# A change to a kernel

A Trainium2 kernel in Tile for eight cores. Each change is traced through the code before it is run; then its result is given, and at the end why.

## The inputs

From the reference program:

~~~python
kernel_name = 'mk_seq_postln_d1_jaxref_r8_557d6e'
~~~

The reference program's inputs, by name, type and shape, before any split over the cores:

~~~text
L0_attn_x: bfloat16 [8, 512, 128]
L0_attn_Wq: bfloat16 [128, 128]
L0_attn_Wk: bfloat16 [128, 64]
L0_attn_Wv: bfloat16 [128, 64]
L0_attn_Wo: bfloat16 [128, 128]
L0_attn_lambda_q1: bfloat16 [4]
L0_attn_lambda_k1: bfloat16 [4]
L0_attn_lambda_q2: bfloat16 [4]
L0_attn_lambda_k2: bfloat16 [4]
L0_attn_rms_w: bfloat16 [8]
L0_ffn_router_w: bfloat16 [128, 8]
L0_ffn_router_b: bfloat16 [8]
L0_ffn_w1: bfloat16 [8, 128, 1024]
L0_ffn_w2: bfloat16 [8, 512, 128]
~~~

## The kernel

This version passes the check below.

~~~python
import math
import numpy as np
import concourse.bass as bass
import concourse.tile as tile
from concourse import mybir
from concourse.kernels.custom_comms.mesh import tile_mesh_allgather_device
F32 = mybir.dt.float32
F16 = mybir.dt.float16
BF16 = mybir.dt.bfloat16
ALU = mybir.AluOpType
ACT = mybir.ActivationFunctionType
AX = mybir.AxisListType
T = 512
E = 128
LAMBDA_INIT = 0.8 - 0.6 * math.exp(-0.3 * 12)
RMS_EPS = 1e-6
LN_EPS = 1e-5
def input_shard_spec():
    return {"L0_attn_x": (("core_a", "core_b", "hbm"), None, None)}
def rope_tables():
    inv = 1.0 / 10000.0 ** (np.arange(0, 4, 2, dtype=np.float32) / 4)
    fr = np.outer(np.arange(T, dtype=np.float32), inv)
    c, s = np.cos(fr).astype(np.float32), np.sin(fr).astype(np.float32)
    ct = np.stack([c[:, 0], c[:, 1], c[:, 0], c[:, 1]])
    st = np.stack([s[:, 0], s[:, 1], -s[:, 0], -s[:, 1]])
    return np.ascontiguousarray(ct), np.ascontiguousarray(st)
I32 = mybir.dt.int32
MAGIC = float(0x5F3759DF)
def row_mask():
    p = np.arange(128)
    return ((p[:, None] % 32) // 4 == np.arange(8)[None, :]).astype(np.float32)
def quad_mask():
    p = np.arange(128) // 4
    return (p[:, None] == p[None, :]).astype(np.float32)
SAFE_SCORE = 10.9
class K:
    pass
def rsqrt_ops(k, out, x, n, tag):
    V, wp = k.V, k.wp
    y = wp.tile([128, n], F32, name="rq_y_" + tag)
    t = wp.tile([128, n], F32, name="rq_t_" + tag)
    V.tensor_scalar(out=t[:].bitcast(I32), in0=x.bitcast(I32), scalar1=1, scalar2=None, op0=ALU.logical_shift_right)
    yield
    V.tensor_scalar(out=y[:].bitcast(I32), in0=t[:].bitcast(I32), scalar1=-1.0, scalar2=MAGIC, op0=ALU.mult, op1=ALU.add)
    yield
    for it in range(2):
        V.scalar_tensor_tensor(out=t[:], in0=y[:], scalar=-0.5, in1=y[:], op0=ALU.mult, op1=ALU.mult)
        yield
        V.tensor_tensor(out=t[:], in0=t[:], in1=x, op=ALU.mult)
        yield
        V.scalar_tensor_tensor(out=out if it else y[:], in0=t[:], scalar=1.5, in1=y[:], op0=ALU.add, op1=ALU.mult)
        yield
def run(ops):
    for _ in ops:
        pass
def weave(*gens):
    gens = list(gens)
    while gens:
        for g in list(gens):
            if next(g, gens) is gens:
                gens.remove(g)
def kernel(tc, ins, outs):
    nc = tc.nc
    out = outs[0]
    with (
        tc.sbuf_pool(name="const", bufs=1) as cp,
        tc.sbuf_pool(name="work", bufs=2) as wp,
        tc.sbuf_pool(name="pt", bufs=8) as pp,
    ):
        k = K()
        k.V, k.S, k.G, k.PE = V, S, G, PE = nc.vector, nc.scalar, nc.gpsimd, nc.tensor
        k.cp, k.wp, k.nc = cp, wp, nc
        k.ins, k.out = ins, out
        load(tc, k, ins)
        k.x1 = cp.tile([128, 4, E], F32, name="x1")
        k.x1b = cp.tile([128, 4, E], BF16, name="x1b")
        k.ei = cp.tile([128, 4], F32, name="ei")
        k.es = cp.tile([128, 4], F32, name="es")
        k.oh3 = cp.tile([128, 8], F32, name="oh3")
        k.x1Tb = cp.tile([128, 128], BF16, name="x1Tb")
        k.lt = cp.tile([128, 3, 8], BF16, name="lt")
        k.ohb = cp.tile([128, 4, 8], BF16, name="ohb")
        k.ob = cp.tile([128, 4, E], BF16, name="ob")
        with tc.psum_pool(name="ps1", bufs=1) as ps1:
            with tc.psum_pool(name="scores", bufs=3) as k.scores:
                with tc.manual_schedule(engines={mybir.EngineType.PE, mybir.EngineType.DVE, mybir.EngineType.Activation}):
                    permute_weights(k)
                    project(tc, k, ps1)
                moe_constants(k)
                k.moe = Sparse(k, ps1)
                attention(tc, k, ps1, pp)
            with tc.psum_pool(name="banks", bufs=1) as k.banks:
                experts(tc, k)
            gather_out(tc, k)
def load(tc, k, ins):
    nc, cp, V, S, G = k.nc, k.cp, k.V, k.S, k.G
    ct, st = rope_tables()
    tab_d = nc.inline_tensor(np.ascontiguousarray(np.stack([ct, st], 1)), name="rope_tab")
    rm_d = nc.inline_tensor(row_mask().astype(np.float16), name="row_mask")
    S.preload_act_table(ACT.Exp)
    k.xt = xt = cp.tile([128, 4, E], BF16, name="xt")
    wq = cp.tile([128, 128], BF16, name="wq")
    wk = cp.tile([128, 64], BF16, name="wk")
    k.wv = wv = cp.tile([128, 64], BF16, name="wv")
    wo = cp.tile([128, 128], BF16, name="wo")
    k.tab = cp.tile([128, 2, T], F32, name="tab")
    k.rmask = cp.tile([128, 8], F16, name="rmask")
    x_v = ins["L0_attn_x"][0].rearrange("(j p) e -> p j e", p=128)
    nc.sync.dma_start(out=xt[:], in_=x_v)
    nc.scalar.dma_start(out=wk[:], in_=ins["L0_attn_Wk"][:, :])
    nc.scalar.dma_start(out=wq[:], in_=ins["L0_attn_Wq"][:, :])
    for lo, hi in ((0, 128), (128, 512)):
        nc.sync.dma_start(out=k.tab[:, :, lo:hi], in_=bass.AP(tab_d, lo, [[0, 32], [2 * T, 4], [T, 2], [1, hi - lo]]))
    nc.scalar.dma_start(out=k.rmask[:], in_=rm_d[:, :])
    nc.scalar.dma_start(out=wv[:], in_=ins["L0_attn_Wv"][:, :])
    nc.scalar.dma_start(out=wo[:], in_=ins["L0_attn_Wo"][:, :])
    k.idb = cp.tile([128, 128], BF16, name="idb")
    k.idf = cp.tile([128, 128], F32, name="idf")
    for t in (k.idb, k.idf):
        G.memset(t[:], 1.0)
        G.affine_select(out=t[:], in_=t[:], compare_op=ALU.is_equal, fill=0.0, base=0,
                        pattern=[[1, 128]], channel_multiplier=-1)
    k.id16 = cp.tile([128, 128], F16, name="id16")
    k.mhalf = cp.tile([128, 4], F32, name="mhalf")
    G.memset(k.mhalf[:], -0.5)
    k.iota8 = cp.tile([128, 8], F32, name="iota8")
    G.iota(k.iota8[:], pattern=[[1, 8]], base=0, channel_multiplier=0, allow_small_or_imprecise_dtypes=True)
    rw = cp.tile([128, 8], BF16, name="rw")
    k.rb = cp.tile([128, 8], BF16, name="rb")
    rms = cp.tile([128, 1], BF16, name="rms")
    lam = cp.tile([128, 4, 4], BF16, name="lam")
    for i, n in enumerate(("q1", "k1", "q2", "k2")):
        nc.sync.dma_start(out=lam[:, i, :], in_=bass.AP(ins["L0_attn_lambda_" + n], 0, [[0, 128], [1, 4]]))
    nc.sync.dma_start(out=rms[:], in_=bass.AP(ins["L0_attn_rms_w"], 0, [[0, 16], [1, 8], [1, 1]]))
    nc.sync.dma_start(out=rw[:], in_=ins["L0_ffn_router_w"][:, :])
    nc.sync.dma_start(out=k.rb[:], in_=bass.AP(ins["L0_ffn_router_b"], 0, [[0, 128], [1, 8]]))
    k.quad = cp.tile([128, 128], F16, name="quad")
    nc.sync.dma_start(out=k.quad[:], in_=nc.inline_tensor(quad_mask().astype(np.float16), name="quad_mask")[:, :])
    k.wq, k.wk = wq, wk
    k.w1 = w1 = cp.tile([128, 8, 1024], BF16, name="w1")
    k.w2 = w2 = cp.tile([128, 8, 4, 128], BF16, name="w2")
    for e in range(0, 8, 2):
        nc.sync.dma_start(out=w1[:, e:e + 2, :], in_=ins["L0_ffn_w1"][e:e + 2].rearrange("e p f -> p e f"))
    for e in range(0, 8, 4):
        nc.sync.dma_start(out=w2[:, e:e + 4], in_=ins["L0_ffn_w2"][e:e + 4].rearrange("e (k p) d -> p e k d", p=128))
    k.late = lam, wo, rms, rw
def permute_weights(k):
    cp, V, S, wq, wk = k.cp, k.V, k.S, k.wq, k.wk
    k.wqp = wqp = cp.tile([128, 2, 128], BF16, name="wqp")
    k.wkp = wkp = cp.tile([128, 2, 128], BF16, name="wkp")
    wq_v = wq[:].rearrange("p (a r1 rep i d) -> p r1 i a rep d", a=4, r1=2, rep=2, i=2)
    wk_v = wk[:].rearrange("p (a r1 i d) -> p r1 i a d", a=4, r1=2, i=2)
    for r1 in range(2):
        for dst, v, eng in ((wkp, wk_v, V.tensor_copy), (wqp, wq_v, S.copy)):
            d = dst[:, :, 64 * r1:64 * r1 + 64].rearrange("p v (i a rep d) -> p v i a rep d", i=2, a=4, rep=2)
            src = v[:, r1].unsqueeze(3).broadcast_to([128, 2, 4, 2, 4]) if dst is wkp else v[:, r1]
            eng(out=d[:, 0], in_=src)
            eng(out=d[:, 1, :, :, :, 0:2], in_=src[:, :, :, :, 2:4])
            eng(out=d[:, 1, :, :, :, 2:4], in_=src[:, :, :, :, 0:2])
def project(tc, k, ps):
    cp, wp, V, S, G, PE = k.cp, k.wp, k.V, k.S, k.G, k.PE
    xT = cp.tile([128, T], BF16, name="xT")
    kq = cp.tile([128, 2, T], F16, name="kq")
    k.qc = kq[:, 1, :]
    k.kq = kq
    k.ksm = cp.tile([128, 8, T], F16, name="ksm")
    k.vext = cp.tile([128, 4, 8, 9], F16, name="vext")
    G.memset(k.vext[:], 1.0)
    xtp = ps.tile([128, T], BF16, name="mm")
    for j in range(4):
        PE.transpose(xtp[:, 128 * j:128 * j + 128], k.xt[:, j, :], k.idb[:])
    V.tensor_copy(out=xT[:, 0:128], in_=xtp[:, 0:128])
    V.tensor_copy(out=xT[:, 128:512], in_=xtp[:, 128:512])
    for pi in range(4):
        piece(k, ps, xT, kq, pi)
        if pi == 0:
            vp = ps.tile([128, 4, 64], F32, name="pv")
            for j in range(4):
                PE.matmul(vp[:, j, :], lhsT=xT[:, 128 * j:128 * j + 128], rhs=k.wv[:], start=True, stop=True)
            S.copy(out=k.vext[:, :, :, 0:8], in_=vp[:].rearrange("p j (g d) -> p j g d", g=8))
    late_constants(k)
def late_constants(k):
    cp, V, G, S = k.cp, k.V, k.G, k.S
    lam, wo, rms, rw = k.late
    lp = cp.tile([128, 2, 4], F32, name="lp")
    lsum = cp.tile([128, 2], F32, name="lsum")
    k.nlam = cp.tile([128, 1], F32, name="nlam")
    lv = lam[:].rearrange("p (m w) d -> p m w d", m=2)
    V.tensor_tensor(out=lp[:], in0=lv[:, :, 0, :], in1=lv[:, :, 1, :], op=ALU.mult)
    V.tensor_reduce(out=lsum[:], in_=lp[:], axis=AX.X, op=ALU.add)
    k.lsum = lsum
    k.wof = cp.tile([128, 128], F32, name="wof")
    V.tensor_scalar(out=k.wof[:], in0=wo[:], scalar1=rms[:, 0:1], scalar2=None, op0=ALU.mult)
    V.tensor_scalar(out=k.wof[:], in0=k.wof[:], scalar1=1.0 - LAMBDA_INIT, scalar2=None, op0=ALU.mult)
    k.rwf = cp.tile([128, 8], F32, name="rwf")
    V.tensor_copy(out=k.rwf[:], in_=rw[:])
    V.tensor_copy(out=k.id16[:], in_=k.idb[:])
def lambda_ops(k):
    lexp = k.cp.tile([128, 2], F32, name="lexp")
    return [
        ("A", 0.0, lambda: k.S.activation(out=lexp[:], in_=k.lsum[:], func=ACT.Exp)),
        ("D", 0.0, lambda: k.V.scalar_tensor_tensor(out=k.nlam[:], in0=lexp[:, 1:2], scalar=-LAMBDA_INIT, in1=lexp[:, 0:1], op0=ALU.add, op1=ALU.subtract)),
    ]
def piece(k, ps, xT, kq, pi):
    wp, V, G, PE = k.wp, k.V, k.G, k.PE
    n = 128
    lo, hi = n * pi, n * pi + n
    pr = ps.tile([128, 2, 2, 128], F32, name="pv" if pi % 2 else "mm")
    for u, wt in enumerate((k.wkp, k.wqp)):
        for v in range(2):
            PE.matmul(pr[:, u, v, :], lhsT=wt[:, v, :], rhs=xT[:, lo:hi], start=True, stop=True)
    m = wp.tile([128, 2, 2, 128], F32, name="m")
    V.tensor_tensor(out=m[:], in0=pr[:], in1=k.tab[:, :, lo:hi].unsqueeze(1).broadcast_to([128, 2, 2, n]), op=ALU.mult)
    V.tensor_tensor(out=kq[:, :, lo:hi], in0=m[:, :, 0, :], in1=m[:, :, 1, :], op=ALU.add)
    for j0, eng in ((0, V), (4, V if pi < 2 else G)):
        eng.tensor_tensor(out=k.ksm[:, j0:j0 + 4, lo:hi], in0=kq[:, 0, lo:hi].unsqueeze(1).broadcast_to([128, 4, n]),
                          in1=k.rmask[:, j0:j0 + 4].unsqueeze(2).broadcast_to([128, 4, n]), op=ALU.mult)
def attention(tc, k, ps1, pp):
    V, S, G, PE = k.V, k.S, k.G, k.PE
    work = []
    for tb in range(4):
        chunks = []
        for rr in (0, 2):
            dg = [(j, tb) for j in range(8)]
            of = [(j, sb) for j in range(8) for sb in range(tb)]
            chunks.append([[bl[4 * i:4 * i + 4] for i in range(len(bl) // 4)] for bl in (dg, of)])
        diag = [((rr, bk), (rr + 1, bk)) for bi in range(2) for rr in (0, 2) for bk in [chunks[rr // 2][0][bi]]]
        off = [((rr, bk), (rr + 1, bk)) for bi in range(2 * tb) for rr in (0, 2) for bk in [chunks[rr // 2][1][bi]]]
        order = []
        for i in range(4):
            order.append(diag[i])
            order += off[i:i + 1]
        order += off[4:]
        n = len(order)
        work += [(tb, c, n, ch) for c, ch in enumerate(order)]
    pvs = {}
    scs, pts = {}, {}
    active = []
    def qk(i):
        tb, c, n, ch = work[i]
        sc = scs[i] = k.scores.tile([128, 2, 512], F32, name="sc")
        for u in range(4):
            for half, (r, bl) in enumerate(ch):
                j, sb = bl[u]
                PE.matmul(sc[:, half, 128 * u:128 * u + 128],
                          lhsT=k.ksm[32 * r:32 * r + 32, j, 128 * sb:128 * sb + 128],
                          rhs=k.qc[32 * r:32 * r + 32, 128 * tb:128 * tb + 128], start=True, stop=True)
    def ex(i):
        tb, c, n, ch = work[i]
        pt = pts[i] = pp.tile([128, 2, 512], F16, name="pt")
        S.activation(out=pt[:], in_=scs[i][:], func=ACT.Exp, scale=0.5)
        if ch[0][1][0][1] == tb:
            G.affine_select(out=pt[:], in_=pt[:], compare_op=ALU.is_ge, fill=0.0, base=0,
                            pattern=[[0, 8], [1, 128]], channel_multiplier=-1)
    def is_diag(i):
        tb, c, n, ch = work[i]
        return ch[0][1][0][1] == tb
    def lag(i):
        tb, c = work[i][:2]
        return (3 if is_diag(i) else 2) + (tb > 0 and c < 2)
    done = {}
    def pvm(i):
        tb, c, n, ch = work[i]
        if tb not in pvs:
            pvs[tb] = ps1.tile([128, 512], F32, name="pv")
            done[tb] = 0
        pv = pvs[tb]
        for half, (r, bl) in enumerate(ch):
            for u in range(4):
                j, sb = bl[u]
                a, rep, r1, ii = j // 2, j % 2, r // 2, r % 2
                g = 2 * a + r1
                m = (2 * g + rep) * 2 + ii
                PE.matmul(pv[:, 9 * m:9 * m + 9], lhsT=pts[i][:, half, 128 * u:128 * u + 128],
                          rhs=k.vext[:, sb, g, :], start=(done[tb] == 0),
                          stop=(done[tb] == 8 * n - 1), skip_group_check=True)
                done[tb] += 1
        if done[tb] == 8 * n:
            ops = block_ops(tc, k, ps1, tb, pv)
            if tb < 3:
                active.append([0, post(ops)])
            else:
                k.last_ops = [o for o in ops if not isinstance(o, int)]
    def steps():
        for it in list(active):
            if it[0] > 0:
                it[0] -= 1
                continue
            w = next(it[1], None)
            if w is None:
                active.remove(it)
            else:
                it[0] = w - 1
    N = len(work)
    queue = []
    active.append([4, post(lambda_ops(k))])
    active.append([7, post(guard_ops(tc, k, ps1))])
    with tc.manual_schedule(engines={mybir.EngineType.PE, mybir.EngineType.Activation}):
        qk(0)
        qk(1)
        for i in range(N + 2):
            if i < N:
                ex(i)
                queue.append(i)
            if i + 2 < N:
                qk(i + 2)
            for q in list(queue):
                if i - q >= lag(q):
                    queue.remove(q)
                    pvm(q)
            if i < N:
                steps()
        for it in active:
            run(it[1])
    with tc.If(k.safe < 128, preferred_fallthrough_block=True):
        shifted_attention(tc, k, ps1, pvs[3])
def experts(tc, k):
    with tc.manual_schedule(engines={mybir.EngineType.PE, mybir.EngineType.Activation, mybir.EngineType.DVE, mybir.EngineType.Pool}):
        silu_table = k.cp.tile([128, 1], F32, name="silu_table")
        k.S.activation(out=silu_table[:], in_=k.exl2[:, 0:1], func=ACT.Silu)
        tail(k)
def guard_ops(tc, k, ps1):
    V, PE, wp = k.V, k.PE, k.wp
    n2 = wp.tile([128, 2], F32, name="n2", bufs=1)
    sq = wp.tile([128, 2, T], F16, name="nsq", bufs=1)
    ok = wp.tile([128, 1], F16, name="okf", bufs=1)
    oki = k.cp.tile([128, 1], I32, name="oki")
    t = {}
    def norms():
        n = k.scores.tile([128, 2, 512], F32, name="sc")
        for u in range(2):
            PE.matmul(n[:, u, :], lhsT=k.quad[:], rhs=sq[:, u, :], start=True, stop=True)
        V.tensor_reduce(out=n2[:], in_=n[:], axis=AX.X, op=ALU.max)
    def count():
        t["n"] = ps1.tile([128, 512], F32, name="mm")
        PE.matmul(t["n"][:, 0:1], lhsT=k.ones16[:], rhs=ok[:], start=True, stop=True)
        V.tensor_copy(out=oki[:], in_=t["n"][:, 0:1])
    def load_flag():
        with tc.block():
            k.safe = k.nc.values_load(oki[0:1, 0:1])
    def op(fn):
        return ("D", 0.0, fn)
    return [
        op(lambda: V.tensor_tensor(out=sq[:], in0=k.kq[:], in1=k.kq[:], op=ALU.mult)), 2,
        op(norms),
        op(lambda: V.tensor_tensor(out=n2[:, 0:1], in0=n2[:, 0:1], in1=n2[:, 1:2], op=ALU.mult)),
        op(lambda: V.tensor_scalar(out=ok[:], in0=n2[:, 0:1], scalar1=4.0 * SAFE_SCORE ** 2, scalar2=None, op0=ALU.is_le)), 3,
        op(count), 6,
        op(load_flag),
    ]
def shifted_attention(tc, k, ps1, pv3):
    V, S, G, PE, wp = k.V, k.S, k.G, k.PE, k.wp
    pvx = wp.tile([128, 4, 288], F32, name="pvx", bufs=1)
    mask = wp.tile([128, 4, T], F32, name="fmask", bufs=1)
    G.memset(mask[:], 0.0)
    G.affine_select(out=mask[:], in_=mask[:], compare_op=ALU.is_ge, fill=-3e38, base=0, pattern=[[128, 4], [-1, T]], channel_multiplier=1)
    qm = wp.tile([128, 4, T], F16, name="fqm", bufs=1)
    G.memset(qm[:], 0.0)
    for r in range(4):
        G.tensor_copy(out=qm[32 * r:32 * r + 32, r, :], in_=k.qc[32 * r:32 * r + 32, :])
    with tc.For_i(0, 4) as tb, tc.For_i(0, 4) as a, tc.For_i(0, 2) as rep:
        for r in range(4):
            sc = k.scores.tile([128, 2, 512], F32, name="sc")
            PE.matmul(sc[:, 0, :], lhsT=qm[:, r, bass.ds(tb * 128, 128)],
                      rhs=k.ksm[:, bass.ds(a * 2 + rep, 1), :].rearrange("p j t -> p (j t)"), start=True, stop=True)
            s = wp.tile([128, T], F32, name="fs")
            V.scalar_tensor_tensor(out=s[:], in0=sc[:, 0, :], scalar=0.5, in1=mask[:, bass.ds(tb, 1), :].rearrange("p j t -> p (j t)"), op0=ALU.mult, op1=ALU.add)
            mx = wp.tile([128, 1], F32, name="fmx")
            V.tensor_reduce(out=mx[:], in_=s[:], axis=AX.X, op=ALU.max)
            V.tensor_scalar(out=s[:], in0=s[:], scalar1=mx[:, 0:1], scalar2=None, op0=ALU.subtract)
            p = wp.tile([128, T], F16, name="fp")
            S.activation(out=p[:], in_=s[:], func=ACT.Exp)
            pT = ps1.tile([128, T], F16, name="mm")
            for b in range(4):
                PE.transpose(pT[:, 128 * b:128 * b + 128], p[:, 128 * b:128 * b + 128], k.id16[:])
            pt = wp.tile([128, T], F16, name="fpt")
            V.tensor_copy(out=pt[:], in_=pT[:])
            for b in range(4):
                PE.matmul(sc[:, 1, 0:9], lhsT=pt[:, 128 * b:128 * b + 128],
                          rhs=k.vext[:, b, bass.ds(a * 2 + r // 2, 1), :].rearrange("p g d -> p (g d)"), start=(b == 0), stop=(b == 3))
            V.tensor_copy(out=pvx[:, bass.ds(tb, 1), bass.ds((a * 8 + rep * 2 + (4 * (r // 2) + r % 2)) * 9, 9)], in_=sc[:, 1, 0:9])
    for tb in range(3):
        run(post(block_ops(tc, k, ps1, tb, pvx[:, tb, :])))
    V.tensor_copy(out=pv3[:, 0:288], in_=pvx[:, 3, :])
class Plan:
    def __init__(self):
        self.nodes = []
    def add(self, eng, dur, fn, deps=(), more=0.0, take=None, give=None, key=None):
        self.nodes.append(dict(eng=eng, dur=dur, fn=fn, deps=list(deps), more=more, key=key, take=take, give=give, start=None, end=None))
        return len(self.nodes) - 1
    def issue(self, room, begin):
        rest = [0.0] * len(self.nodes)
        for i in reversed(range(len(self.nodes))):
            n = self.nodes[i]
            rest[i] = max(rest[i] + n["dur"], n["dur"] + n["more"])
            for d in n["deps"]:
                assert d < i
                rest[d] = max(rest[d], rest[i] + (0.2 if self.nodes[d]["eng"] != n["eng"] else 0.13 if n["eng"] in "DG" else 0.06))
        for n, r in zip(self.nodes, rest):
            n["rank"] = -r - LEAD.get(n["key"], 0.0)
        free = dict(begin)
        left = list(range(len(self.nodes)))
        ret = {r: [] for r in room}
        order = []
        while left:
            cand = {}
            for i in left:
                n = self.nodes[i]
                if any(self.nodes[d]["end"] is None for d in n["deps"]):
                    continue
                st = free[n["eng"]]
                for d in n["deps"]:
                    dn = self.nodes[d]
                    st = max(st, dn["end"] + (0.2 if dn["eng"] != n["eng"] else 0.13 if n["eng"] in "DG" else 0.06))
                if n["take"] and room[n["take"]] == 0:
                    if not ret[n["take"]]:
                        continue
                    st = max(st, min(ret[n["take"]]) + 0.2)
                cand.setdefault(n["eng"], []).append((st, n["rank"], i))
            picks = []
            for eng, c in cand.items():
                first = min(c)[0]
                rank, st, i = min((rank, st, i) for st, rank, i in c if st <= first + SLACK[eng])
                fill = [(r, s, j) for s, r, j in c if s + max(self.nodes[j]["dur"], 0.07) <= st + 0.04 and s < st]
                picks.append(min(fill) if fill else (rank, st, i))
            _, st, i = min(picks, key=lambda p: (p[1], p[0], p[2]))
            n = self.nodes[i]
            left.remove(i)
            n["start"], n["end"] = st, st + n["dur"]
            free[n["eng"]] = st + max(n["dur"], 0.07)
            if n["take"]:
                if room[n["take"]]:
                    room[n["take"]] -= 1
                else:
                    ret[n["take"]].remove(min(ret[n["take"]]))
            if n["give"]:
                ret[n["give"]].append(n["end"])
            order.append(i)
        for i in sorted(order, key=lambda i: (self.nodes[i]["start"], order.index(i))):
            self.nodes[i]["fn"]()
        return max(n["end"] for n in self.nodes)
SLACK = {"P": 0.3, "A": 0.3, "D": 0.25, "G": 0.3, "S": 0.0}
def tail(k):
    pl, moe = Plan(), k.moe
    V, S, G = k.V, k.S, k.G
    dn = Dense(k, moe.ps1)
    add = pl.add
    prev = ()
    x1t = oh = None
    for o in k.last_ops:
        prev = (add(*o, deps=prev, key="O" if x1t else "X"),)
        if o[0] == "A" and x1t is None:
            x1t = prev
    oh = prev
    prev = ()
    for o in prob_ops(k, 2, k.exl2):
        prev = (add(*o, deps=prev, key="E"),)
    es2 = (add("G", 0.25, lambda: G.tensor_copy(out=moe.esb[:], in_=k.es[:, 0:NB]), deps=prev),)
    low = add("G", 0.9, moe.low_part)
    names = {"count": add("P", 0.25, moe.count, key="R")}
    for name, dur, after, _, fn in moe.rank_ops():
        names[name] = add("D", dur, fn, deps=[names[a] for a in after], key="R")
    w1o = add("S", 6.4, lambda: None, deps=(names["load"],))
    w2o = add("S", 3.7, lambda: None, deps=(w1o,))
    prev = (names["slots"],)
    perms = [add("D", 0.36, lambda tb=tb: moe.permute(tb), deps=prev, key="R") for tb in range(NB)]
    g0 = add("P", 1.28, lambda: moe.gather(0), key="G", deps=perms, take="bank")
    g1 = add("P", 0.8, lambda: moe.gather(1), key="G1", deps=perms, take="bank")
    xs0 = add("A", 0.48, lambda: moe.gathered(0), key="G", deps=(g0,), give="bank")
    xs1 = add("A", 0.32, lambda: moe.gathered(1), key="G1", deps=(g1,))
    sb = add("P", 1.0, moe.slot_prob, key="B", deps=(g1,) + es2)
    sbc = add("D", 0.14, moe.slot_prob_copy, key="B", deps=(sb, xs1), give="bank")
    dg = add("A", 0.95, moe.diag, key="T", deps=prev)
    sp = add("P", 0.32, moe.slots_row, key="T", deps=(dg, g1), take="bank")
    sl = add("A", 0.37, moe.slots_copy, key="T", deps=(sp,), give="bank")
    pts = [add("G" if b < POOL_PT else "D", 1.22 if b < POOL_PT else 0.23, lambda b=b: moe.transposed(b), deps=(sl,), key="T2") for b in range(7)]
    def unit(src, args, deps, n, pe, how, key):
        ua = add("P", pe / 2, lambda: src.up(*args, 0), deps=deps, take="bank", key=key)
        ug = add("P", pe / 2, lambda: src.up(*args, 1), deps=(ua,), take="bank", key=key)
        a = add("A", 0.05 + n / 1200, lambda: src.act(*args), deps=(ua,), give="bank", key=key)
        if how == "D":
            return add("D", 0.07 + n / 960, lambda: src.mul(*args, how), deps=(a, ug), give="bank", key=key)
        c = add("A", 0.05 + n / 1200, lambda: src.gcopy(*args), deps=(ug,), give="bank", key=key)
        return add("G" if how == "P" else "D", 1.15 * n / 512 if how == "P" else 0.07 + n / 1920, lambda: src.mul(*args, how), deps=(a, c), key=key)
    lo_us = [unit(moe, (f, 0, 512), (xs0,), 512, 0.43, how, "L%d" % f) for f, how in zip(range(4), LO)]
    hi_us = [unit(moe, (f, 512, NSLOT), (xs1, w1o), 320, 0.32, how, "H%d" % f) for f, how in zip(range(4), HI)]
    d0 = add("P", 0.65, lambda: moe.down(0, 4, 0), key="Y", deps=lo_us, take="pv")
    d1 = add("P", 0.65, lambda: moe.down(4, 8, 0), key="Y", deps=lo_us + [d0])
    y0 = add("A", 0.66, lambda: moe.down_copy(0, 8, 0), key="Y", deps=(d0, d1, sbc), give="pv")
    d2 = add("P", 0.9, lambda: moe.down(0, NOV, 512), key="Y2", deps=hi_us + [y0, w2o], take="bank")
    y1 = add("A", 0.48, lambda: moe.down_copy(0, NOV, 512), key="Y2", deps=(d2,), give="bank")
    zr = add("P", 1.19, moe.residual, key="Z", deps=(y0, low), take="pv")
    zb = add("P", 0.8, lambda: moe.unsort(0, 4), key="Z1", deps=(zr, y0, *pts[0:4]))
    z = add("P", 0.6, lambda: moe.unsort(4, 7), key="Z2", deps=(zb, y1, *pts[4:7]))
    prev = (z,)
    for eng, dur, fn, give in moe.finish_ops():
        prev = (add(eng, dur, fn, deps=prev, more=A_AHEAD, give=give, key="F"),)
    last = d = None
    for e, how in zip(range(8), LAST):
        u = unit(dn, (e,), x1t, 512, 0.53, how, "D%d" % e)
        d = add("P", 0.3, lambda e=e: dn.down(e), key="D%d" % e, deps=(u,) + oh + ((d,) if e else ()), take="y")
        deps = (d,) + oh + ((last,) if last is not None else ())
        last = add("D", 0.263, lambda e=e: dn.acc_add(e), key="C", deps=deps, more=1.9, give="y")
    pl.issue(dict(bank=5, pv=1, y=2), dict(P=0.7, A=0.5, D=0.7, G=0.0, S=0.0))
    dn.finish()
def gather_out(tc, k):
    nc = k.nc
    parts = [(lo, hi, k.cp.tile([128, 8, (hi - lo) * 128], BF16, name="every%d" % lo)) for lo, hi in ((0, 3), (3, 4))]
    with tc.collective(replica_groups=[list(range(8))], shared_outs=[every[:] for _, _, every in parts], sems=2) as cc:
        for (lo, hi, every), sem in zip(parts, cc.sems):
            cc.remote_dma_broadcast_einops(every[:], k.ob[:, lo:hi].rearrange("p j e -> p (j e)"), remote_sem=sem, repeat="R p f -> S p R f")
            cc.wait_inc(sem, 16, acquire=[every[:]])
    for lo, hi, every in parts:
        for b in range(0, 8, 4):
            if hi - lo == 1:
                (nc.scalar if b else nc.sync).dma_start(out=k.out[b:b + 4, 128 * lo:128 * hi, :].rearrange("b p e -> p b e"), in_=every[:, b:b + 4, :])
            else:
                for c in range(b, b + 4):
                    nc.sync.dma_start(out=k.out[c, 128 * lo:128 * hi, :].rearrange("(p j) e -> p (j e)", p=128), in_=every[:, c, :])
def block_ops(tc, k, ps1, tb, pv):
    wp, V, S, G, PE = k.wp, k.V, k.S, k.G, k.PE
    ops, t = [], {}
    def op(eng, dur, fn):
        ops.append((eng, dur, fn))
    def new(name, shape, dtype=F32):
        t[name] = wp.tile(shape, dtype, name=name)
        return t[name]
    pvv = pv[:, 0:288].rearrange("p (m c) -> p m c", c=9)
    op("D", 0.265, lambda: V.reciprocal(out=new("rl", [128, 32])[:], in_=pvv[:, :, 8]))
    op("D", 0.335, lambda: V.tensor_tensor(out=new("am", [128, 32, 8])[:], in0=pvv[:, :, 0:8], in1=t["rl"][:].unsqueeze(2).broadcast_to([128, 32, 8]), op=ALU.mult))
    def amv(i):
        return t["am"][:].rearrange("p (h i) d -> p h i d", i=2)[:, :, i, :]
    op("D", 0.263, lambda: V.scalar_tensor_tensor(out=new("at", [128, 16, 8])[:], in0=amv(1), scalar=k.nlam[:, 0:1], in1=amv(0), op0=ALU.mult, op1=ALU.add))
    op("D", 0.202, lambda: V.tensor_tensor(out=new("sq", [128, 16, 8])[:], in0=t["at"][:], in1=t["at"][:], op=ALU.mult))
    op("D", 0.202, lambda: V.tensor_reduce(out=new("ss", [128, 16])[:], in_=t["sq"][:], axis=AX.X, op=ALU.add))
    op("D", 0.077, lambda: V.tensor_scalar(out=t["ss"][:], in0=t["ss"][:], scalar1=0.125, scalar2=RMS_EPS, op0=ALU.mult, op1=ALU.add))
    def rsqrt_list(dst, src, n, tag):
        box = []
        def start():
            box.append(rsqrt_ops(k, dst(), src(), n, tag))
            next(box[0])
        op("D", 0.08, start)
        for _ in range(7):
            op("D", 0.08, lambda: next(box[0], None))
    rsqrt_list(lambda: new("rs", [128, 16])[:], lambda: t["ss"][:], 16, "rms")
    op("D", 0.202, lambda: V.tensor_tensor(out=new("an", [128, 16, 8])[:], in0=t["at"][:], in1=t["rs"][:].unsqueeze(2).broadcast_to([128, 16, 8]), op=ALU.mult))
    ops.append(6)
    def mm():
        t["ms"] = ps1.tile([128, 512], F32, name="mm")
        return t["ms"]
    op("P", 0.213, lambda: PE.transpose(mm()[:, 0:128], t["an"][:].rearrange("p h d -> p (h d)"), k.idf[:]))
    op("D", 0.2, lambda: V.tensor_copy(out=new("anT", [128, 128])[:], in_=t["ms"][:, 0:128]))
    ops.append(2)
    op("P", 0.426, lambda: PE.matmul(mm()[:, 0:128], lhsT=t["anT"][:], rhs=k.wof[:], start=True, stop=True))
    op("D", 0.2, lambda: V.tensor_tensor(out=new("h", [128, 128])[:], in0=t["ms"][:, 0:128], in1=k.xt[:, tb, :], op=ALU.add))
    x1 = k.x1[:, tb, :]
    op("D", 0.2, lambda: V.bn_stats(out=new("st6a", [128, V.BN_STATS_DIM])[:], in_=t["h"][:]))
    op("D", 0.075, lambda: V.bn_aggr(out=new("mva", [128, 2])[:], in_=t["st6a"][:]))
    new_rs = lambda: new("rsa", [128, 1])[:]
    if tb == 3:
        op("G", 0.175, lambda: G.tensor_scalar(out=new_rs(), in0=t["mva"][:, 1:2], scalar1=LN_EPS, scalar2=None, op0=ALU.add))
        op("G", 0.505, lambda: G.tensor_tensor(out=t["rsa"][:], in0=t["rsa"][:], in1=k.mhalf[:, 0:1], op=ALU.pow))
    else:
        op("D", 0.07, lambda: V.tensor_scalar(out=new("vea", [128, 1])[:], in0=t["mva"][:, 1:2], scalar1=LN_EPS, scalar2=None, op0=ALU.add))
        rsqrt_list(new_rs, lambda: t["vea"][:], 1, "lna")
    op("D", 0.256, lambda: V.tensor_scalar(out=x1, in0=t["h"][:], scalar1=t["mva"][:, 0:1], scalar2=t["rsa"][:, 0:1], op0=ALU.subtract, op1=ALU.mult))
    ops.append(4 if tb == 2 else 5)
    op("P", 0.213, lambda: PE.transpose(mm()[:, 0:128], x1, k.idf[:]))
    op("D", 0.2, lambda: V.tensor_copy(out=new("x1T", [128, 128])[:], in_=t["ms"][:, 0:128]))
    if tb < 3:
        op("D", 0.135, lambda: V.tensor_copy(out=k.x1b[:, tb, :], in_=x1))
    else:
        op("A", 0.16, lambda: S.copy(out=k.x1Tb[:], in_=t["ms"][:, 0:128]))
    ops.append(2)
    op("P", 0.1, lambda: PE.matmul(mm()[:, 0:8], lhsT=t["x1T"][:], rhs=k.rwf[:], start=True, stop=True))
    op("D", 0.077, lambda: V.tensor_tensor(out=new("lg", [128, 8])[:], in0=t["ms"][:, 0:8], in1=k.rb[:], op=ALU.add))
    op("D", 0.15, lambda: V.max_with_indices(out_max=new("mx", [128, 8])[:], out_indices=new("mi", [128, 8], mybir.dt.uint32)[:], in_=t["lg"][:]))
    ei = k.ei[:, tb:tb + 1]
    op("D", 0.07, lambda: V.tensor_copy(out=ei, in_=t["mi"][:, 0:1]))
    if tb < 3:
        op("D", 0.133, lambda: V.tensor_scalar(out=k.ohb[:, tb, :], in0=k.iota8[:], scalar1=ei, scalar2=None, op0=ALU.is_equal))
        op("D", 0.133, lambda: V.tensor_scalar(out=k.lt[:, tb, :], in0=k.iota8[:], scalar1=ei, scalar2=None, op0=ALU.is_lt))
    exl = k.exl2 if tb == 2 else wp.tile([128, 8], F32, name="exl")
    op("D", 0.133, lambda: V.tensor_scalar(out=exl[:], in0=t["lg"][:], scalar1=t["mx"][:, 0:1], scalar2=None, op0=ALU.subtract))
    if tb == 2:
        return ops
    ops.append(2)
    return ops + prob_ops(k, tb, exl)
def prob_ops(k, tb, exl):
    wp, V, S = k.wp, k.V, k.S
    ops, t = [], {"exl": exl}
    def op(eng, dur, fn):
        ops.append((eng, dur, fn))
    def new(name, shape, dtype=F32):
        t[name] = wp.tile(shape, dtype, name=name)
        return t[name]
    es = k.es[:, tb:tb + 1]
    if tb < 2:
        op("A", 0.1, lambda: S.activation(out=t["exl"][:], in_=t["exl"][:], func=ACT.Exp))
    else:
        op("A", 0.1, lambda: S.activation(out=new("rth", [128, 8])[:], in_=t["exl"][:], func=ACT.Tanh, scale=0.5))
        op("D", 0.073, lambda: V.tensor_scalar(out=new("rdn", [128, 8])[:], in0=t["rth"][:], scalar1=-1.0, scalar2=1.0, op0=ALU.mult, op1=ALU.add))
        op("D", 0.119, lambda: V.reciprocal(out=t["rdn"][:], in_=t["rdn"][:]))
        op("D", 0.077, lambda: V.scalar_tensor_tensor(out=t["exl"][:], in0=t["rth"][:], scalar=1.0, in1=t["rdn"][:], op0=ALU.add, op1=ALU.mult))
    op("D", 0.077, lambda: V.tensor_reduce(out=es, in_=t["exl"][:], axis=AX.X, op=ALU.add))
    op("D", 0.075, lambda: V.reciprocal(out=es, in_=es))
    if tb == 3:
        op("D", 0.194, lambda: V.tensor_scalar(out=k.oh3[:], in0=k.iota8[:], scalar1=k.ei[:, 3:4], scalar2=es, op0=ALU.is_equal, op1=ALU.mult))
    return ops
def post(ops):
    for o in ops:
        if isinstance(o, int):
            yield o
        else:
            o[2]()
    yield 1
class Dense:
    def __init__(self, k, ps1):
        self.k, self.ps1 = k, ps1
        self.acc = k.wp.tile([128, 128], F32, name="acc", bufs=1)
        self.prev = k.x1[:, 3, :]
        self.u, self.ag, self.th, self.gb, self.y = {}, {}, {}, {}, {}
    def up(self, e, h):
        k, PE = self.k, self.k.PE
        ag = self.ag[e, h] = k.banks.tile([128, 512], F32, name="bank", bufs=5)
        for f in range(4):
            PE.matmul(ag[:, 128 * f:128 * f + 128], lhsT=k.w1[:, e, 512 * h + 128 * f:512 * h + 128 * f + 128], rhs=k.x1Tb[:], start=True, stop=True)
    def act(self, e):
        self.th[e] = self.k.wp.tile([128, 512], BF16, name="dth", bufs=8)
        self.k.S.activation(out=self.th[e][:], in_=self.ag[e, 0][:], func=ACT.Silu)
    def gcopy(self, e):
        self.gb[e] = self.k.wp.tile([128, 512], BF16, name="dgb", bufs=8)
        self.k.S.copy(out=self.gb[e][:], in_=self.ag[e, 1][:])
    def mul(self, e, how):
        k = self.k
        u = self.u[e] = k.wp.tile([128, 512], BF16, name="du", bufs=8)
        in1 = self.ag[e, 1][:] if how == "D" else self.gb[e][:]
        (k.G if how == "P" else k.V).tensor_tensor(out=u[:], in0=self.th[e][:], in1=in1, op=ALU.mult)
    def down(self, e):
        k, PE = self.k, self.k.PE
        ms = self.y[e] = (k.banks.tile([128, 512], F32, name="y", bufs=1) if e % 2 else self.ps1.tile([128, 512], F32, name="mm"))[:, 0:128]
        for f in range(4):
            PE.matmul(ms, lhsT=self.u[e][:, 128 * f:128 * f + 128], rhs=k.w2[:, e, f, :], start=(f == 0), stop=(f == 3))
    def acc_add(self, e):
        self.k.V.scalar_tensor_tensor(out=self.acc[:], in0=self.y[e], scalar=self.k.oh3[:, e:e + 1], in1=self.prev, op0=ALU.mult, op1=ALU.add)
        self.prev = self.acc[:]
    def finish(self):
        layernorm(self.k, self.k.ob[:, 3, :], self.acc[:], "d")
NB = 3
BS = 64
NOV = 5
POOL_PT = 1
A_AHEAD = 6.0
LO, HI, LAST = "DDAD", "ADDD", "DAPDDPPP"
LEAD = {"B": 5.2, "C": 19.4, "D0": 2.1, "D1": -2.4, "D2": 1.7, "D3": 3.8, "D4": -18.8, "D5": -18.6, "D6": 13.5, "D7": -27.8, "E": -25.8, "F": 7.8, "G": 33.7, "G1": 8.2, "H0": -21.1, "H1": 21.9, "H2": 15.9, "H3": 27.2, "L0": 34.5, "L1": -4.3, "L2": 22.4, "L3": -4.2, "O": 6.8, "R": 8.8, "T": -23.8, "T2": -5.7, "X": -1.0, "Y": 29.5, "Y2": -41.4, "Z": -48.9, "Z1": 49.1, "Z2": -0.8}
NSLOT = 8 * BS + NOV * BS
def moe_constants(k):
    cp, V, G = k.cp, k.V, k.G
    k.tri = cp.tile([128, 128], BF16, name="tri")
    k.ones = cp.tile([128, 128], BF16, name="ones")
    k.ones16 = cp.tile([128, 128], F16, name="ones16")
    G.memset(k.ones[:], 1.0)
    G.memset(k.ones16[:], 1.0)
    G.affine_select(out=k.tri[:], in_=k.ones[:], compare_op=ALU.is_ge, fill=0.0, base=-1,
                    pattern=[[1, 128]], channel_multiplier=-1)
    k.iotas = cp.tile([128, NSLOT], F16, name="iotas")
    G.iota(k.iotas[:], pattern=[[1, NSLOT]], base=0, channel_multiplier=0, allow_small_or_imprecise_dtypes=True)
    k.iotap = cp.tile([128, 7], F32, name="iotap")
    G.iota(k.iotap[:], pattern=[[128, 7]], base=0, channel_multiplier=1, allow_small_or_imprecise_dtypes=True)
    k.thr = cp.tile([128, 8, NOV], F32, name="thr")
    G.iota(k.thr[:], pattern=[[0, 8], [BS, NOV]], base=BS, channel_multiplier=0, allow_small_or_imprecise_dtypes=True)
    k.sel = cp.tile([128, NB, NB, 128], BF16, name="sel")
    for tb in range(NB):
        for c in range(NB):
            G.affine_select(out=k.sel[:, tb, c, :], in_=k.ones[:], compare_op=ALU.is_equal, fill=0.0, base=c - 128 * tb,
                            pattern=[[NB, 128]], channel_multiplier=-1)
    k.kio = cp.tile([128, NOV, 8], F32, name="kio")
    G.iota(k.kio[:], pattern=[[1, NOV], [0, 8]], base=0, channel_multiplier=0, allow_small_or_imprecise_dtypes=True)
    k.exl2 = cp.tile([128, 8], F32, name="exl2")
    k.cum = cp.tile([128, 4, 12], F32, name="cum")
    G.memset(k.cum[:], 0.0)
    k.w1o = cp.tile([128, NOV, 1024], BF16, name="w1o")
    k.w2o = cp.tile([128, NOV, 4, 128], BF16, name="w2o")
class Sparse:
    def __init__(self, k, ps1):
        self.k, self.ps1 = k, ps1
        cp, wp = k.cp, k.wp
        self.xs = cp.tile([128, NSLOT], BF16, name="xs")
        self.us = cp.tile([128, 4, NSLOT], BF16, name="us")
        self.permT = cp.tile([128, 7, 128 * NB], BF16, name="permT")
        self.x1l = cp.tile([128, NB, 128], BF16, name="x1l")
        self.esb = cp.tile([128, NB], BF16, name="esb")
        self.ess = cp.tile([128, 7], F32, name="ess")
        self.ys = cp.tile([128, 7, 128], BF16, name="ys")
        self.perm = cp.tile([128, NB, NSLOT], BF16, name="perm")
        self.slot = cp.tile([128, NB], F32, name="slot")
        self.xp, self.ag, self.th, self.gb = {}, {}, {}, {}
        k.G.memset(self.ys[:, 6, :], 0.0)
    def count(self):
        k, PE = self.k, self.k.PE
        self.rk = rk = self.ps1.tile([128, 512], F32, name="mm")
        for t2 in range(NB):
            PE.matmul(rk[:, 8 * NB:8 * NB + 8], lhsT=k.ones[:], rhs=k.ohb[:, t2, :], start=(t2 == 0), stop=(t2 == NB - 1))
        for tb in range(NB):
            for t2 in range(tb + 1):
                PE.matmul(rk[:, 8 * tb:8 * tb + 8], lhsT=(k.tri if t2 == tb else k.ones)[:], rhs=k.ohb[:, t2, :],
                          start=(t2 == 0), stop=(t2 == tb))
    def rank_ops(self):
        k, nc, wp, V, cum = self.k, self.k.nc, self.k.wp, self.k.V, self.k.cum
        n8 = [128, NB, 8]
        ei = k.ei[:, 0:NB]
        slot = self.slot
        c1 = wp.tile([128, 8, NOV], F32, name="c1")
        m1 = wp.tile(n8, F32, name="m1s")
        rank = wp.tile([128, NB], F32, name="rank")
        m2 = wp.tile(n8, F32, name="m2s")
        bs = wp.tile([128, NB], F32, name="bs")
        cst = wp.tile([128, NB], F32, name="cst")
        c2 = wp.tile([128, NOV, 8], F32, name="c2")
        je = wp.tile([128, NOV], F32, name="je")
        jei = wp.tile([128, NOV], I32, name="jei")
        ob = cum[:, 0, 4:12]
        TT, TS, STT, RED = V.tensor_tensor, V.tensor_scalar, V.scalar_tensor_tensor, V.tensor_reduce
        def cums(i, d):
            return lambda: TT(out=cum[:, i + 1, 4:12], in0=cum[:, i, 4:12], in1=cum[:, i, 4 - d:12 - d], op=ALU.add)
        def load():
            TS(out=jei[:], in0=je[:], scalar1=7.0, scalar2=None, op0=ALU.min)
            eids = []
            for o in range(NOV):
                eid = nc.sync.value_load(jei[0:1, o:o + 1], min_val=0, max_val=7)
                eids.append(eid)
                nc.sync.dma_start(out=k.w1o[:, o, :], in_=k.ins["L0_ffn_w1"][bass.ds(eid, 1)].rearrange("e p f -> p (e f)"))
            for o, eid in enumerate(eids):
                nc.sync.dma_start(out=k.w2o[:, o], in_=k.ins["L0_ffn_w2"][bass.ds(eid, 1)].rearrange("e (k p) d -> p (e k) d", p=128))
        return [
            ("m1", 0.09, ["count"], 1, lambda: TT(out=m1[:], in0=self.rk[:, 0:8 * NB].rearrange("p (t e) -> p t e", e=8), in1=k.ohb[:, 0:NB, :], op=ALU.mult)),
            ("c1", 0.11, ["m1"], 1, lambda: TT(out=c1[:], in0=self.rk[:, 8 * NB:8 * NB + 8].unsqueeze(2).broadcast_to([128, 8, NOV]), in1=k.thr[:], op=ALU.is_gt)),
            ("rank", 0.09, ["m1"], 1, lambda: RED(out=rank[:], in_=m1[:], axis=AX.X, op=ALU.add)),
            ("ob", 0.11, ["c1"], 1, lambda: RED(out=ob, in_=c1[:], axis=AX.X, op=ALU.add)),
            ("cst", 0.07, [], 1.2, lambda: TS(out=cst[:], in0=ei, scalar1=-float(BS), scalar2=float(7 * BS), op0=ALU.mult, op1=ALU.add)),
            ("m2", 0.09, ["ob"], 1, lambda: TT(out=m2[:], in0=ob.unsqueeze(1).broadcast_to(n8), in1=k.lt[:, 0:NB, :], op=ALU.mult)),
            ("slot", 0.07, ["rank"], 1.1, lambda: STT(out=slot[:], in0=ei, scalar=float(BS), in1=rank[:], op0=ALU.mult, op1=ALU.add)),
            ("bs", 0.09, ["m2"], 1, lambda: RED(out=bs[:], in_=m2[:], axis=AX.X, op=ALU.add)),
            ("bs2", 0.07, ["bs", "cst"], 1, lambda: STT(out=bs[:], in0=bs[:], scalar=float(BS), in1=cst[:], op0=ALU.mult, op1=ALU.add)),
            ("bs3", 0.07, ["bs2", "rank"], 1, lambda: STT(out=bs[:], in0=rank[:], scalar=float(BS), in1=bs[:], op0=ALU.is_ge, op1=ALU.mult)),
            ("slots", 0.07, ["bs3", "slot"], 1, lambda: TT(out=slot[:], in0=slot[:], in1=bs[:], op=ALU.add)),
            ("cum1", 0.08, ["ob"], 1.5, cums(0, 1)),
            ("cum2", 0.08, ["cum1"], 1.5, cums(1, 2)),
            ("cum3", 0.08, ["cum2"], 1.5, cums(2, 4)),
            ("c2", 0.11, ["cum3"], 1.5, lambda: TT(out=c2[:], in0=cum[:, 3, 4:12].unsqueeze(1).broadcast_to([128, NOV, 8]), in1=k.kio[:], op=ALU.is_le)),
            ("je", 0.11, ["c2"], 1.5, lambda: RED(out=je[:], in_=c2[:], axis=AX.X, op=ALU.add)),
            ("load", 0.07, ["je"], 1.5, load),
        ]
    def permute(self, tb):
        k = self.k
        k.V.tensor_scalar(out=self.perm[:, tb, :], in0=k.iotas[:], scalar1=self.slot[:, tb:tb + 1], scalar2=None, op0=ALU.is_equal)
    def gather(self, part):
        k = self.k
        lo, hi = ((0, 512), (512, NSLOT))[part]
        self.xp[part] = k.banks.tile([128, 512], F32, name="bank", bufs=5)
        for tb in range(NB):
            k.PE.matmul(self.xp[part][:, 0:hi - lo], lhsT=k.x1b[:, tb, :], rhs=self.perm[:, tb, lo:hi], start=(tb == 0), stop=(tb == NB - 1))
    def gathered(self, part):
        lo, hi = ((0, 512), (512, NSLOT))[part]
        self.k.S.copy(out=self.xs[:, lo:hi], in_=self.xp[part][:, 0:hi - lo])
    def diag(self):
        k = self.k
        self.dg = k.wp.tile([128, NB, 128], F16, name="dg", bufs=1)
        for tb in range(NB):
            k.S.activation(out=self.dg[:, tb, :], in_=k.id16[:], func=ACT.Copy, scale=self.slot[:, tb:tb + 1])
    def slots_row(self):
        self.sp = self.k.banks.tile([128, 512], F32, name="bank", bufs=5)
        self.k.PE.matmul(self.sp[:, 0:128 * NB], lhsT=self.k.ones16[:], rhs=self.dg[:].rearrange("p t c -> p (t c)"), start=True, stop=True)
    def slots_copy(self):
        self.sl = self.k.wp.tile([128, 128 * NB], F16, name="sl", bufs=1)
        self.k.S.copy(out=self.sl[:], in_=self.sp[:, 0:128 * NB])
    def transposed(self, b):
        (self.k.G if b < POOL_PT else self.k.V).tensor_scalar(out=self.permT[:, b, :], in0=self.sl[:], scalar1=self.k.iotap[:, b:b + 1], scalar2=None, op0=ALU.is_equal)
    def up(self, f, lo, hi, h):
        k, PE = self.k, self.k.PE
        ag = self.ag[f, lo, h] = k.banks.tile([128, 512], F32, name="bank", bufs=5)
        for e in range((hi - lo) // BS):
            w = k.w1[:, e, :] if lo == 0 else k.w1o[:, e, :]
            PE.matmul(ag[:, BS * e:BS * e + BS], lhsT=w[:, 512 * h + 128 * f:512 * h + 128 * f + 128], rhs=self.xs[:, lo + BS * e:lo + BS * e + BS], start=True, stop=True)
    def act(self, f, lo, hi):
        th = self.th[f, lo] = self.k.wp.tile([128, 512], BF16, name="th", bufs=8)
        self.k.S.activation(out=th[:, 0:hi - lo], in_=self.ag[f, lo, 0][:, 0:hi - lo], func=ACT.Silu)
    def gcopy(self, f, lo, hi):
        gb = self.gb[f, lo] = self.k.wp.tile([128, 512], BF16, name="gb", bufs=8)
        self.k.S.copy(out=gb[:, 0:hi - lo], in_=self.ag[f, lo, 1][:, 0:hi - lo])
    def mul(self, f, lo, hi, how):
        k, n = self.k, hi - lo
        in1 = self.ag[f, lo, 1][:, 0:n] if how == "D" else self.gb[f, lo][:, 0:n]
        (k.G if how == "P" else k.V).tensor_tensor(out=self.us[:, f, lo:hi], in0=self.th[f, lo][:, 0:n], in1=in1, op=ALU.mult)
    def low_part(self):
        k = self.k
        k.G.tensor_tensor(out=self.x1l[:], in0=k.x1[:, 0:NB, :], in1=k.x1b[:, 0:NB, :], op=ALU.subtract)
    def slot_prob(self):
        for b in range(7):
            n = 128 if b < 6 else 64
            for tb in range(NB):
                self.k.PE.matmul(self.xp[1][0:n, 448 + b:449 + b], lhsT=self.perm[:, tb, 128 * b:128 * b + n], rhs=self.esb[:, tb:tb + 1],
                                 start=(tb == 0), stop=(tb == NB - 1))
    def slot_prob_copy(self):
        self.k.V.tensor_copy(out=self.ess[:, 0:6], in_=self.xp[1][:, 448:454])
        self.k.V.tensor_copy(out=self.ess[0:64, 6:7], in_=self.xp[1][0:64, 454:455])
    def down(self, e0, e1, lo):
        k = self.k
        if e0 == 0:
            self.yp = k.banks.tile([128, 512], F32, name="bank", bufs=5) if lo else self.ps1.tile([128, 512], F32, name="pv")
        for e in range(e0, e1):
            w = k.w2o[:, e] if lo else k.w2[:, e]
            p0 = 64 * (e % 2)
            c = e // 2 * 128
            for f in range(4):
                k.PE.matmul(self.yp[p0:p0 + 64, c:c + 128], lhsT=self.us[:, f, lo + BS * e:lo + BS * e + BS], rhs=w[:, f, :], start=(f == 0), stop=(f == 3))
    def down_copy(self, e0, e1, lo):
        k, ys, yp = self.k, self.ys, self.yp
        for e in range(e0, e1, 2):
            n, c = (128 if e + 1 < e1 else 64), e // 2
            b = lo // 128 + c
            k.S.activation(out=ys[0:n, b, :], in_=yp[0:n, 128 * c:128 * c + 128], func=ACT.Copy, scale=self.ess[0:n, b:b + 1])
    def residual(self):
        k = self.k
        self.z = self.ps1.tile([128, 512], F32, name="pv")
        for c in range(NB):
            for i, src in enumerate((k.x1b, self.x1l)):
                for tb in range(NB):
                    k.PE.matmul(self.z[:, 128 * c:128 * c + 128], lhsT=k.sel[:, tb, c, :], rhs=src[:, tb, :],
                                start=(c == i == tb == 0), stop=False, skip_group_check=True)
    def unsort(self, b0, b1):
        v = self.permT[:].rearrange("p b (q c) -> p b c q", c=NB)
        for c in range(NB):
            for b in range(b0, b1):
                self.k.PE.matmul(self.z[:, 128 * c:128 * c + 128], lhsT=v[:, b, c, :], rhs=self.ys[:, b, :],
                                 start=False, stop=(b == 6 and c == NB - 1), skip_group_check=True)
    def finish_ops(self):
        k, V, G, wp = self.k, self.k.V, self.k.G, self.k.wp
        st6 = wp.tile([128, NB, V.BN_STATS_DIM], F32, name="st6s")
        mv = wp.tile([128, NB, 2], F32, name="mvs")
        rs = wp.tile([128, NB], F32, name="rss")
        ops = []
        for tb in range(NB):
            ops.append(("D", 0.2, lambda tb=tb: V.bn_stats(out=st6[:, tb, :], in_=self.z[:, 128 * tb:128 * tb + 128]), None))
        for tb in range(NB):
            ops.append(("D", 0.075, lambda tb=tb: V.bn_aggr(out=mv[:, tb, :], in_=st6[:, tb, :]), None))
        ops.append(("G", 0.18, lambda: G.tensor_scalar(out=rs[:], in0=mv[:, :, 1], scalar1=LN_EPS, scalar2=None, op0=ALU.add), None))
        ops.append(("G", 0.83, lambda: G.tensor_tensor(out=rs[:], in0=rs[:], in1=k.mhalf[:, 0:NB], op=ALU.pow), None))
        for tb in range(NB):
            ops.append(("D", 0.256, lambda tb=tb: V.tensor_scalar(out=k.ob[:, tb, :], in0=self.z[:, 128 * tb:128 * tb + 128], scalar1=mv[:, tb, 0:1], scalar2=rs[:, tb:tb + 1], op0=ALU.subtract, op1=ALU.mult), None))
        return ops
def layernorm(k, out, h, tag, pool=True):
    V, G, wp = k.V, k.G, k.wp
    if len(h.shape) == 2:
        out, h = out.unsqueeze(1), h.unsqueeze(1)
    n = h.shape[1]
    st6 = wp.tile([128, n, V.BN_STATS_DIM], F32, name="st6" + tag)
    mv = wp.tile([128, n, 2], F32, name="mv" + tag)
    for i in range(n):
        V.bn_stats(out=st6[:, i, :], in_=h[:, i, :])
        V.bn_aggr(out=mv[:, i, :], in_=st6[:, i, :])
    rs = wp.tile([128, n], F32, name="rs" + tag)
    if pool:
        G.tensor_scalar(out=rs[:], in0=mv[:, :, 1], scalar1=LN_EPS, scalar2=None, op0=ALU.add)
        G.tensor_tensor(out=rs[:], in0=rs[:], in1=k.mhalf[:, 0:n], op=ALU.pow)
    else:
        ve = wp.tile([128, n], F32, name="ve" + tag)
        V.tensor_scalar(out=ve[:], in0=mv[:, :, 1], scalar1=LN_EPS, scalar2=None, op0=ALU.add)
        run(rsqrt_ops(k, rs[:], ve[:], n, "ln" + tag))
    for i in range(n):
        V.tensor_scalar(out=out[:, i, :], in0=h[:, i, :], scalar1=mv[:, i, 0:1], scalar2=rs[:, i:i + 1], op0=ALU.subtract, op1=ALU.mult)
~~~

## The check

Each version is built for the chip and then run in the instruction-level simulator with its race detector on. The run must end, and the outputs must be finite and agree with the reference within bounds. A version can fail by a data race, a semaphore race, a deadlock, NaN or inf, wrong values, a read of memory that it has not written, or a refusal by the build. The simulator fills memory that was never written with NaN and refuses most reads of bytes that still belong to an earlier tile. Tile gives a tile its slot at its first write; tiles of one tag take their slots in the order in which the code first writes them, while other ready work may be reordered; a deadlock over slots is found when the kernel is built.

## Change 1, to the kernel above

~~~diff
--- before.py
+++ after.py
@@ -205,7 +205,7 @@
     wp, V, G, PE = k.wp, k.V, k.G, k.PE
     n = 128
     lo, hi = n * pi, n * pi + n
-    pr = ps.tile([128, 2, 2, 128], F32, name="pv" if pi % 2 else "mm")
+    pr = ps.tile([128, 2, 2, 128], F32, name="pv" if pi == 1 else "mm")
     for u, wt in enumerate((k.wkp, k.wqp)):
         for v in range(2):
             PE.matmul(pr[:, u, v, :], lhsT=wt[:, v, :], rhs=xT[:, lo:hi], start=True, stop=True)
@@ -293,8 +293,8 @@
                 it[0] = w - 1
     N = len(work)
     queue = []
-    active.append([4, post(lambda_ops(k))])
-    active.append([7, post(guard_ops(tc, k, ps1))])
+    active.append([5, post(lambda_ops(k))])
+    active.append([9, post(guard_ops(tc, k, ps1))])
     with tc.manual_schedule(engines={mybir.EngineType.PE, mybir.EngineType.Activation}):
         qk(0)
         qk(1)
~~~

### Trace

1. Hunk 1, in `piece`: the tag of `pr` changes from `"pv" if pi % 2 else "mm"` to `"pv" if pi == 1 else "mm"`. Only `pi == 3` differs: its PSUM tile `[128, 2, 2, 128]` F32 moves from tag "pv" to tag "mm" of `ps1` (bufs=1). Hunk 2, in `attention`: the start counters of `lambda_ops` and `guard_ops` go from 4 to 5 and from 7 to 9. These move the issue points of `lexp`, `nlam`, `sq`, `n2`, `ok`, `oki`, of one "sc" tile and one "mm" tile, and of `k.safe`.

2. Size of the moved tile: 2*2*128*4 = 2048 bytes per partition, one bank. Tag "mm" already holds `[128, 512]` F32 tiles of 2048 bytes, so neither tag grows. Banks: "mm" 1, "pv" 1, "sc" 3 * 2 = 6, total 8. This fits as before.

3. Tag orders in `project`. Before: mm: `xtp`, pi0, pi2; pv: pi1 and `vp`. In code order `piece(0)` runs first, then `vp` (pv), `piece(1)` (pv), `piece(2)` (mm), `piece(3)` (now mm). New order on mm: `xtp`, p0, p2, p3; on pv: `vp`, p1, then `pvs[0]`. Can p3 on mm form a cycle? Its first write is a PE matmul that waits for the DVE multiply `m` of piece 2 to release mm.

4. PE, DVE and Activation are under `manual_schedule`, so their queues follow code order. PE: p2 matmuls, p3 matmuls. DVE: p2 `m`, p2 `kq` add, p2 `ksm`, p3 `m`. The p2 `m` product needs p2's matmuls, the loaded `k.tab` and a "m" slot (bufs=2, two trips earlier, read by the piece 0 add). Nothing that p2 `m` needs sits behind the p3 matmuls, so the wait ends. It costs overlap alone.

5. Next users: "pv" goes to `pvs[0]` after p1's reader, an earlier DVE operation. "mm" goes after p3 to `count` of the guard or `mm()` of block 0; both come later in code order and p3's `m` precedes them on DVE. Closed.

6. The start=True of p3's four matmuls clears bits over the whole bank on each quadrant, as the Trainium skill's PSUM page states. Each is a complete single-matmul group with disjoint columns, so nothing accumulates across them; values stay.

7. Hunk 2: counters. Loop order per i is `ex`, `qk(i+2)`, `pvm`, `steps`. Work counts: tb=0 has 4 chunks, tb=1 has 4 + 4 = 8, tb=2 12, tb=3 16; N = 40. A counter of 5 gives lambda its first operation at i=5, because steps 0 to 4 decrement. `post` yields None after the first operation, so w is None. Does that remove the generator early? `next(it[1], None)` would return None if `post` yielded None, but `post` yields only ints and a final 1: all operations between ints run in one step. So `lexp` and `nlam` both issue at i=5.

8. Who reads `nlam` first? Block 0's `at` operation. tb=0 chunks are i=0..3, all diagonal, lag 3: `pvm(3)` at i=6, where `active.append([0, post(ops)])` happens, and in the same `steps` call block 0 begins. Lambda issued at i=5, before i=6. The writer of `nlam` still precedes its reader in code. Had the counter been 7 the read would come first; at 5 it holds.

9. Guard at 9: i=9 issues `sq` and yields 2, so it[0]=1; i=10 decrements; i=11 `norms`, `n2` multiply, `ok`, yields 3, it[0]=2; i=12, 13 decrement; i=14 `count`, yields 6, it[0]=5; i=15 to 19 decrement; i=20 `load_flag`. Well below 40, so `k.safe` exists before `tc.If`.

10. The `norms` "sc" tile at i=11 comes after `qk(13)`. With three slots: sc11 was read by `ex(11)`, sc12 and sc13 are pending. The guard tile takes sc11's slot, released by an issued activation; its reader is a DVE reduce. `qk(14)` at i=12 takes sc12's slot after `ex(12)`. `qk(15)` and `qk(16)` take sc13's slot after `ex(13)` and the guard's after the reduce, in one order or the other. No cycle: the reduce depends on PE and earlier DVE work.

11. The "mm" tile of `count` at i=14 against blocks' tiles: block 0 starts at i=6: first part, yield 6, so i=12 transpose and `anT` copy, yield 2; i=14 the `wof` matmul and `h`, up to x1, yield 5. Is a block tile held open across the guard's allocation? `t["ms"]` readers: `anT` copy at i=12 in the same burst; `h` add in the i=14 burst. At i=14 block 0 sits in `active` after the guard, so `count` is whole first, its copy `oki` issued, then `mm()`. Each of these "mm" tiles, of `count` and of the blocks stepped in the loop, is written and read within a burst, so interleaving on one slot is safe whichever goes first.

12. Would DVE, unscheduled there, reorder into a deadlock? "mm" first writes are all on PE in code order; each reader depends on its own tile plus SBUF work earlier in code. The `ok` write precedes `count` by i=11. Temporaries "n2", "nsq", "okf" have bufs=1 and one user. `ones16` is written in `moe_constants` earlier.

13. Weighing: the riskiest access is the `nlam` read in block 0, closed by lambda at i=5 before `pvm(3)` at i=6; the mm slot for p3 is closed by p2's `m` earlier on DVE. No fault found; the forecast is a pass.

Verdict before the run: it passes the check (chance of passing: 93 in 100).

### Result

The version passed the check.

## Why change 1 passed

A near version read memory that it had not written, or went out of bounds:

~~~text
concourse.bass_interp.WorkerFailure: Worker process crashed during simulation: 1 (exit code 1), 2 (exit code 1), 3 (exit code 1), 4 (exit code 1), 5 (exit code 1), 6 (exit code 1), 7 (exit code 1), 8 (exit code 1)
Worker 1 raised RuntimeError: Attempt to read data for sbuf tensor nlam_242 (id: 46) accessed memory that's uninitialized
(The other workers' errors are in this exception's `raised`, and on stderr.)
~~~

From that version to this one:

~~~diff
--- before.py
+++ after.py
@@ -206,5 +206,5 @@
     n = 128
     lo, hi = n * pi, n * pi + n
-    pr = ps.tile([128, 2, 2, 128], F32, name="pv" if pi % 2 else "mm")
+    pr = ps.tile([128, 2, 2, 128], F32, name="pv" if pi == 1 else "mm")
     for u, wt in enumerate((k.wkp, k.wqp)):
         for v in range(2):
@@ -294,5 +294,5 @@
     N = len(work)
     queue = []
-    active.append([7, post(lambda_ops(k))])
+    active.append([5, post(lambda_ops(k))])
     active.append([9, post(guard_ops(tc, k, ps1))])
     with tc.manual_schedule(engines={mybir.EngineType.PE, mybir.EngineType.Activation}):
~~~

The change could most easily have broken at `nlam`, the tile that block 0's `at` operation takes as `scalar=k.nlam[:, 0:1]`. Its writer is the last of `lambda_ops`, issued by `steps()` once the counter has run down.

With `active.append([5, post(lambda_ops(k))])` five trips decrement, i=0 to 4, so both lambda operations issue at i=5. Block 0 has four diagonal chunks, i=0 to 3, with lag 3; `pvm(3)` therefore runs at i=6, appends `[0, post(ops)]`, and `steps()` in that same trip runs the block up to its first int, which includes the `nlam` read. The writer is traced one trip earlier, so Tile orders the read behind it.

The near version had 7 there. The read was traced at i=6 and the write at i=7, so Tile saw no earlier writer to wait for. Its message names `nlam_242` as uninitialized memory; it does not name the instruction, but the `at` operation of `block_ops` is the only reader of `k.nlam` in the code, and only block 0's is traced before the write at i=7. The rule, from the code: in straight code, without a manual dependency, Tile orders a read after a write only if the write is traced first.

The other hunk is sound: `pr` of piece 3 takes the single "mm" bank after piece 2's DVE multiply, which does not depend on piece 3.

On a chip. No chip run of this version is shown, and a pass in the simulator leaves that open.

The trace in hindsight. The forecast was right. Step 8 decided it: lambda at i=5, `pvm(3)` at i=6, and "Had the counter been 7 the read would come first", which the near version's run bears out.

Step 3 is false in its old list, "pv: pi1 and `vp`": before the change pv also held pi3, since `pi % 2` is 1 for 3. Step 7 is false at "`post` yields None after the first operation"; `post` yields only the ints in the list and a final 1, as the same step then says.

The recounts hold: 8 banks, N = 40, guard bursts at i=9, 11, 14 and 20. The pass includes the build, where a deadlock over slots would be found, so it settles that the guard's "sc" and "mm" tiles and piece 3's move cause no slot deadlock.

To carry over. When a counter that delays issuing operations is moved in a Tile kernel, count the loop trip at which the writer is traced and the trip of its first reader, including a generator appended and stepped in the same trip.
